# A change to a kernel

A Trainium2 kernel in raw Bass. Each change is traced through the code before it is run; then its result is given, and at the end why.

## The inputs

The reference program's inputs, by name, type and shape:

~~~text
L0_attn_x: float32 [8, 256, 128]
L0_attn_W_w: float32 [3072, 128]
L0_attn_W_b: float32 [3072]
L0_attn_out_w: float32 [128, 1024]
L0_attn_out_b: float32 [128]
L0_ffn_weight: float32 [128, 128]
L1_attn_in_proj_w: float32 [4, 512, 128]
L1_attn_conv_w: float32 [4, 256, 1, 4]
L1_attn_conv_b: float32 [4, 256]
L1_attn_x_proj_w: float32 [4, 40, 256]
L1_attn_dt_proj_w: float32 [4, 256, 8]
L1_attn_dt_proj_b: float32 [4, 256]
L1_attn_A_log: float32 [4, 256, 16]
L1_attn_D_skip: float32 [4, 256]
L1_attn_out_proj_w: float32 [4, 128, 256]
L1_attn_ln_w: float32 [4, 128]
L1_attn_ln_b: float32 [4, 128]
L1_attn_fnorm_w: float32 [128]
L1_attn_fnorm_b: float32 [128]
L1_ffn_router_w: float32 [16, 128]
L1_ffn_router_bias: float32 [16]
L1_ffn_up_proj: float32 [16, 128, 64]
L1_ffn_gate_proj: float32 [16, 128, 64]
L1_ffn_down_proj: float32 [16, 64, 128]
L1_ffn_sh_gate: float32 [128, 128]
L1_ffn_sh_up: float32 [128, 128]
L1_ffn_sh_down: float32 [128, 128]
L2_attn_wq_lin: float32 [128, 128]
L2_attn_bq_lin: float32 [128]
L2_attn_wk_lin: float32 [128, 128]
L2_attn_bk_lin: float32 [128]
L2_attn_wv_lin: float32 [128, 128]
L2_attn_bv_lin: float32 [128]
L2_attn_wq_loc: float32 [128, 128]
L2_attn_bq_loc: float32 [128]
L2_attn_wk_loc: float32 [128, 128]
L2_attn_bk_loc: float32 [128]
L2_attn_wv_loc: float32 [128, 128]
L2_attn_bv_loc: float32 [128]
L2_attn_wo: float32 [128, 128]
L2_attn_bo: float32 [128]
L2_attn_wg1: float32 [384, 128]
L2_attn_bg1: float32 [128]
L2_attn_wg2: float32 [128, 128]
L2_attn_bg2: float32 [128]
L2_attn_rel_bias: float32 [129, 16]
L2_attn_ln_g: float32 [128]
L2_attn_ln_b: float32 [128]
L2_ffn_router_w: float32 [128, 16]
L2_ffn_router_b: float32 [16]
L2_ffn_w1: float32 [16, 128, 256]
L2_ffn_b1: float32 [16, 256]
L2_ffn_w2: float32 [16, 256, 128]
L2_ffn_b2: float32 [16, 128]
L3_attn_Wqg: float32 [128, 1280]
L3_attn_Wkv: float32 [128, 1280]
L3_attn_Wout: float32 [1024, 128]
L3_ffn_qweights: int32 [6, 128, 128]
L3_ffn_scales: float32 [6, 128, 8]
L3_ffn_biases: float32 [6, 128]
L3_ffn_lora_a: float32 [6, 32, 128]
L3_ffn_lora_b: float32 [6, 128, 32]
L3_ffn_ln_gamma: float32 [3, 128]
L3_ffn_ln_beta: float32 [3, 128]
~~~

## The kernel

This version passes the check below. Parts that the changes do not touch are left out, as marked.

~~~python
from contextlib import ExitStack
import numpy as np
import concourse.bass as bass
from concourse import mybir
F32 = mybir.dt.float32
BF16 = mybir.dt.bfloat16
I32 = mybir.dt.int32
U32 = mybir.dt.uint32
ALU = mybir.AluOpType
ACT = mybir.ActivationFunctionType
AX_X = mybir.AxisListType.X
P = 128
B, S = 8, 256
TS = S // P
W = TS * P
EPS = 1e-5
PACKS = {
    "a0": dict(ffn=128, wq=1024, wk=1024, wv=1024, wo=1024, bq=8, bk=8, bv=1024, bo=128),
    "m1": dict(rw=16, rb=32, up=1024, gate=1024, down=1024, shg=128, shu=128, shd=128),
    "mb": {f"{n}{l}": c for l in range(4) for n, c in dict(
        taps=1024, inx=256, inz=256, cb=2, xp=80, dtw=256, alog=32, dsk=2,
        outw=256, lnw=1, lnb=1).items()},
# ... lines 23 to 49 left out
    K.live_sems = []
# ... lines 51 to 71 left out
def norm_vector(K, N, dve, link, src, n, before=None):
# ... lines 73 to 97 left out
def norm_pool(K, N, pool, n):
    pool.wait_ge(N.stats, n + 1)
    pool.sem_inc(N.pool, 1)
# ... lines 101 to 103 left out
def norm_tensor(K, N, pe, n, dst):
    pe.wait_ge(N.xn, n + 1)
    for j in range(TS):
        i = pe.transpose(dst[:, j * P:(j + 1) * P], N.out[:, j * P:(j + 1) * P], K.ident[:, :])
    i.then_inc(N.xt, 1)
def stage_signed_ffn(K, tag):
    nc = K.nc
    with ExitStack() as scope:
        K.scope = scope
# ... lines 113 to 116 left out
        link_s, xnt_ready, prod, done = make_sems(K, tag, "dve_chain xnt_ready product_ready seq_done")
        with nc.Block() as block:
            K.start_loads(block, tag)
            @block.vector
            def _(dve):
                dve.sem_inc(done, 1)
# ... lines 123 to 127 left out
                with dve.Fori(0, B) as s:
                    link = chain(dve, link_s)
                    norm_vector(K, N, dve, link, lambda j: K.x[:, bass.ds(s * W + j * P, P)], s)
# ... lines 131 to 133 left out
                    xs = K.x[:, bass.ds(s * W, W)]
                    dve.scalar_tensor_tensor(xs, K.ps[1][:, 0:W], 0.5, xs, ALU.mult, ALU.add).then_inc(done, 1)
# ... lines 136 to 140 left out
            def _(pe):
                pe.wait_ge(K.consts_ready, K.N_CONST)
                with pe.Fori(0, B) as s:
                    norm_tensor(K, N, pe, s, K.ps[0])
                    pe.wait_ge(xnt_ready, s + 1)
                    pe.wait_ge(done, s + 1)
# ... lines 147 to 150 left out
def over_sequences(eng, slot, slots, tail):
    def main(now, last, nxt):
        for i in range(slots):
            slot(i, now, last, nxt)
# ... lines 155 to 159 left out
    for i in range(tail):
        slot(i, None, (B - 1, 1), None)
# ... lines 162 to 164 left out
def stage_softmax_attention(K, tag):
# ... lines 166 to 168 left out
    with ExitStack() as scope:
        K.scope = scope
# ... lines 171 to 182 left out
        (link_s, xnt_ready, v_ps, v_ready, qk_ps, qk_ready, sc_ready, max_ready, exp_ready, normed,
         pt_ps, pt_ready, av_ps, ot_ready, y_ps, done) = make_sems(
# ... lines 185 to 193 left out
        with nc.Block() as block:
            K.start_loads(block, tag)
            @block.vector
            def _(dve):
                for sem in (qk_ready, done):
                    dve.sem_inc(sem, 1)
                dve.sem_inc(ot_ready, 2)
# ... lines 201 to 212 left out
                def prepare(i, s, q):
                    xs = lambda j: K.x[:, bass.ds(s * W + j * P, P)]
                    if i == STATS:
                        link = chain(dve, link_s)
                        for j in range(TS):
                            k = dve.bn_stats(N.bn[:, j, :], xs(j))
# ... lines 219 to 222 left out
                    if i == APPLY:
                        dve.wait_ge(N.rstd, s + 1)
                        for j in range(TS):
                            k = dve.tensor_scalar(N.out[:, j * P:(j + 1) * P], xs(j), N.mv[:, j, 0:1],
# ... lines 227 to 233 left out
                def slot(i, now, last, nxt):
# ... lines 235 to 251 left out
                    if last and i == ADD:
                        s, q = last
                        link = chain(dve, link_s)
                        for j in range(TS):
                            xj = K.x[:, bass.ds(s * W + j * P, P)]
# ... lines 257 to 259 left out
                        xs = K.x[:, bass.ds(s * W, W)]
                        dve.tensor_tensor(xs, K.ps[7][:, 0:W], xs, ALU.add).then_inc(done, 1)
# ... lines 262 to 277 left out
                over_sequences(dve, slot, G, TAIL)
# ... lines 279 to 283 left out
            def _(act):
                act.sem_inc(exp_ready, 2)
                act.sem_inc(pt_ready, 2)
                def slot(i, now, last, nxt):
# ... lines 288 to 298 left out
                    if at:
                        s, q, p = at
                        act.wait_ge(av_ps, s * G + p + 1)
                        for h in (2 * p, 2 * p + 1):
                            act.wait_ge(pt_ps, s * H + h + 5)
                            act.activation(probst[:, h % 4, :, :], K.ps[4 + h % 2][:, :], ACT.Copy).then_inc(pt_ready, 1)
                over_sequences(act, slot, G, 1)
            @block.tensor
            def _(pe):
                pe.sem_inc(pt_ps, 4)
                pe.sem_inc(av_ps, 2)
# ... lines 310 to 322 left out
                def transposed_input(s, free):
                    pe.wait_ge(done, free)
                    norm_tensor(K, N, pe, s, K.ps[7])
                def slot(i, now, last, nxt):
# ... lines 327 to 346 left out
                    if at:
                        s, q, p = at
                        for h in (2 * p, 2 * p + 1):
                            pe.wait_ge(normed, s * H + h + 1)
                            pe.wait_ge(pt_ready, s * H + h + 1)
                            for c in range(TS):
                                for t in range(TS):
                                    k = pe.transpose(K.ps[4 + h % 2][:, c * S + t * P:c * S + (t + 1) * P],
                                                     probs[:, h % 4, t, c * P:(c + 1) * P], K.ident[:, :])
# ... lines 356 to 390 left out
                over_sequences(pe, slot, G, TAIL)
# ... lines 392 to 449 left out
def route_tensor_transpose(K, R, pe, s):
    pe.wait_ge(R.comb, s + 1)
    for j in range(TS):
        i = pe.transpose(K.ps[1][0:E, W + j * P:W + (j + 1) * P], R.out[:, j, :], K.ident[:, :])
# ... lines 454 to 462 left out
def stage_gated_experts(K, tag):
    nc = K.nc
    G = E // 2
    with ExitStack() as scope:
        K.scope = scope
# ... lines 468 to 474 left out
        (link_s, xnt_ready, gu_ps, silu_ready, c_ps, gated_ready, hid_ready, y_ps, done, down_done, zeroed) = make_sems(
# ... lines 476 to 490 left out
        with nc.Block() as block:
            K.start_loads(block, tag)
            @block.vector
            def _(dve):
                dve.sem_inc(done, 1)
# ... lines 496 to 499 left out
                def prepare(s, n):
                    xs = lambda j: K.x[:, bass.ds(s * W + j * P, P)]
                    if n == STATS:
                        norm_stats(N, dve, xs)
                    if n == APPLY:
                        norm_apply(N, dve, xs, s)
# ... lines 506 to 508 left out
                def main(s, more):
# ... lines 510 to 512 left out
                    for n, g in enumerate(ORDER):
# ... lines 514 to 518 left out
                        if g == G:
                            link(i)
                            dve.sem_inc(gated_ready, 1)
                            dve.sem_inc(hid_ready, 1)
# ... lines 523 to 531 left out
                    for j in range(TS):
                        xj = K.x[:, bass.ds(s * W + j * P, P)]
                        i = dve.scalar_tensor_tensor(xj, K.ps[6 + j][:, 0:P], 0.5, xj, ALU.mult, ALU.add)
                    i.then_inc(done, 1)
# ... lines 536 to 550 left out
            def _(pe):
# ... lines 552 to 556 left out
                def main(s, more):
                    pe.wait_ge(xnt_ready, s + 1)
                    pe.wait_ge(done, s + 1)
# ... lines 560 to 576 left out
                    for n in range(NG):
# ... lines 578 to 586 left out
                        if n == NG - 1:
                            pe.wait_ge(down_done, s * NG + NG)
                            pe.sem_inc(y_ps, 1)
# ... lines 590 to 592 left out
def stage_gelu_experts(K, tag):
    nc = K.nc
    with ExitStack() as scope:
        K.scope = scope
# ... lines 597 to 602 left out
        (link_s, xnt_ready, h_ps, gelu_ready, c_ps, hid_ready, y_ps, done, down_done) = make_sems(
# ... lines 604 to 614 left out
        with nc.Block() as block:
            K.start_loads(block, tag)
            @block.vector
            def _(dve):
                dve.sem_inc(done, 1)
# ... lines 620 to 623 left out
                def prepare(s, n):
                    xs = lambda j: K.x[:, bass.ds(s * W + j * P, P)]
                    if n == STATS:
                        norm_stats(N, dve, xs)
                    if n == APPLY:
                        norm_apply(N, dve, xs, s)
# ... lines 630 to 632 left out
                def main(s, more):
# ... lines 634 to 648 left out
                    for j in range(TS):
                        xj = K.x[:, bass.ds(s * W + j * P, P)]
                        i = dve.scalar_tensor_tensor(xj, K.ps[6 + j][:, 0:P], 0.5, xj, ALU.mult, ALU.add)
                    i.then_inc(done, 1)
# ... lines 653 to 671 left out
            def _(pe):
# ... lines 673 to 677 left out
                def main(s, more):
                    pe.wait_ge(xnt_ready, s + 1)
                    pe.wait_ge(done, s + 1)
# ... lines 681 to 717 left out
                    pe.sem_inc(y_ps, 1)
                over_sequences(pe, prepare, main)
def stage_state_space(K, tag):
    nc = K.nc
    L, NS, KC = 4, 16, 4
    C = 2
    with ExitStack() as scope:
        K.scope = scope
        sb = K.sb
        xm = sb(f"{tag}_xm", [P, B * W])
        aneg = sb(f"{tag}_a_neg", [P, L, C * NS])
        skip = sb(f"{tag}_skip_diagonal", [P, L, C, P])
        xpad = sb(f"{tag}_xn_padded", [P, 2, KC - 1 + S])
        xc = sb(f"{tag}_conv", [P, 2, C, S])
        zs = sb(f"{tag}_gate", [P, 2, C, S])
        dt = sb(f"{tag}_dt", [P, 2, C, S])
        du = sb(f"{tag}_dt_u", [P, 2, C, S])
        rows = sb(f"{tag}_bc_dt_rows", [64, S])
        va = sb(f"{tag}_dt_abs", [P, C, S])
        ve = sb(f"{tag}_dt_exp", [P, C, S])
        vl = sb(f"{tag}_dt_ln", [P, C, S])
        vu = sb(f"{tag}_dt_one_plus", [P, C, S])
        vw = sb(f"{tag}_dt_correction", [P, C, S])
        dbu = sb(f"{tag}_dbu", [P, 4, 2, C, S])
        h = sb(f"{tag}_state", [P, 4, 2, C, S])
        hc = sb(f"{tag}_state_c", [P, 4, 2, C, S])
        yg = sb(f"{tag}_y_gated", [P, C, S])
# ... lines 745 to 750 left out
        with nc.Block() as block:
            K.start_loads(block, tag)
            @block.vector
            def _(dve):
# ... lines 755 to 767 left out
                for l in range(L):
                    for c in range(C):
                        dve.tensor_scalar(skip[:, l, c, :], K.ident[:, :], field(K, "mb", f"dsk{l}")[:, c:c + 1], None,
# ... lines 771 to 774 left out
                for s in range(B):
                    for j in range(TS):
                        dve.tensor_scalar(xm[:, s * W + j * P:s * W + (j + 1) * P], K.x[:, s * W + j * P:s * W + (j + 1) * P],
# ... lines 778 to 789 left out
                        t = taps[:, k * 256:(k + 1) * 256]
                        pool.tensor_tensor(t, t, inx, ALU.mult)
            @block.scalar
            def _(act):
                act.wait_ge(K.loaded["mb"], 16)
                for l in range(L):
                    act.activation(aneg[:, l, :], field(K, "mb", f"alog{l}"), ACT.Exp).then_inc(exp_s, 1)
        clear_sems(K)
        state_space_layers(K, tag, dict(locals()))
        clear_sems(K)
        add_s, = make_sems(K, tag, "added")
        with nc.Block() as block:
            @block.vector
            def _(dve):
                dve.tensor_tensor(K.x[:, :], K.x[:, :], xm[:, :], ALU.add).then_inc(add_s, 1)
                dve.wait_ge(add_s, 1)
def state_space_layers(K, tag, m):
    nc = K.nc
    L, NS, KC, C = m["L"], m["NS"], m["KC"], m["C"]
    (xm, aneg, skip, xpad, xc, zs, dt, du, rows, va, ve, vl, vu, vw, dbu, h, hc, yg, spread) = (
        m[n] for n in "xm aneg skip xpad xc zs dt du rows va ve vl vu vw dbu h hc yg spread".split())
    NP = NS // 2
    BY_POOL = (3, 6)
    flat = lambda a: a.rearrange("p c t -> p (c t)")
    flat2 = lambda a: a.rearrange("p n c t -> p (n c t)")
    decay = lambda j: K.psum[:, (j % 2) * 1024:(j % 2) * 1024 + 1024]
    y_bank = lambda q: K.ps[4 + q]
    scratch = nc.dram_tensor(f"{tag}_bc_rows", (2 * NS, S), F32, kind="Internal").ap()
    with ExitStack() as scope:
        K.scope = scope
        N = Norm(K, tag)
        (dve_s, act_s, dve_hold, xn_ready, xin_ps, z_ps, xc_ready, z_ready, bc_ps, rows_ready, rows_out, dt_ps,
         abs_ready, exp_ready, ln_ready, part_ready, vw_ready, dt_ready, dup_ready, dus_ready, da_ready, dbu_dve, dbu_pool,
         h_ready, hc_ready, sum_done, yg_ready, out_ps, done) = make_sems(
            K, tag, "dve_chain act_chain dve_hold xn_ready conv_product gate_product conv_ready gate_ready "
                    "bc_product rows_ready rows_written dt_product abs_ready exp_ready ln_ready "
                    "one_plus_ready correction_ready dt_ready dtu_in_bank dtu_ready decay_ready dbu_by_vector "
                    "dbu_by_pool state_ready state_c_ready sum_issued y_gated_ready out_product unit_done")
        loaded = make_sems(K, tag, " ".join(f"spread_loaded{k}" for k in range(4)))
        f = lambda l, n: field(K, "mb", f"{n}{l}")
        def over_units(eng, slot, tail):
            at = lambda l, s, q: (l, s, q) if s < B else (l + 1, s - B, q) if l + 1 < L else None
            def main(l, s, q, last):
                for i in range(NP):
                    slot(i, (l, s, q), last, at(l, s + 1, 1 - q) if isinstance(s, int) else (l, s + 1, 1 - q),
                         at(l, s + 2, q) if isinstance(s, int) else (l, s + 2, q))
            for l in range(L):
                main(l, 0, 0, (l - 1, B - 1, 1) if l > 0 else None)
                with eng.Fori(0, 2) as pair:
                    for d in (1, 2):
                        main(l, pair * 2 + d, d % 2, (l, pair * 2 + (d - 1), 1 - d % 2))
                for s in range(5, B):
                    main(l, s, s % 2, (l, s - 1, 1 - s % 2))
            for i in range(tail):
                slot(i, None, (L - 1, B - 1, 1), None, None)
        def before_units(prepare):
            for i in range(NP):
                prepare(i, None, (0, 0, 0))
            for i in range(NP):
                prepare(i, (0, 0, 0), (0, 1, 1))
        both = lambda a: a.unsqueeze(1).broadcast_to([P, 2, C, S])
        b_rows = lambda j: spread[:, j // 2, 2 * (j % 2):2 * (j % 2) + 2, :].unsqueeze(2).broadcast_to([P, 2, C, S])
        c_rows = lambda j: spread[:, j // 2, 4 + 2 * (j % 2):4 + 2 * (j % 2) + 2, :].unsqueeze(2).broadcast_to([P, 2, C, S])
        pool_count = lambda u, j: u * len(BY_POOL) + BY_POOL.index(j) + 1
        dve_count = lambda u, j: u * (NP - len(BY_POOL)) + [n for n in range(NP) if n not in BY_POOL].index(j) + 1
        with nc.Block() as block:
            @block.sync
            def _(sp):
                for u in range(L * B):
                    sp.wait_ge(rows_ready, u + 1)
                    if u:
                        for k in range(4):
                            sp.wait_ge(loaded[k], u * 16)
                    sp.dma_start(scratch, rows[0:2 * NS, :]).then_inc(rows_out, 16)
                    sp.wait_ge(rows_out, u * 16 + 16)
                    for k in range(4):
                        if u:
                            sp.wait_ge(hc_ready, u * NP - NP + 2 * k + 2)
                        src = scratch.rearrange("(k r) t -> k (r t)", k=4)[k:k + 1, :].broadcast_to([P, 8 * S])
                        sp.dma_start(spread[:, k, :, :], src).then_inc(loaded[k], 16)
# ... lines 870 to 876 stand in the diff
                        a = s + l * B
                        xs = lambda t: xm[:, bass.ds(s * W + t * P, P)]
                    if after and i == 2:
                        link = chain(dve, dve_s)
                        if l > 0:
                            dve.wait_ge(done, a - B + 3)
                        for t in range(TS):
                            k = dve.bn_stats(N.bn[:, t, :], xs(t))
                        link(k)
                        for t in range(TS):
                            k = dve.bn_aggr(N.mv[:, t, :], N.bn[:, t, :])
                        k.then_inc(N.stats, 1)
                    if nxt and i == 4:
                        b = nxt[1] + nxt[0] * B
                        link = chain(dve, dve_s)
                        dve.wait_ge(part_ready, b + 1)
                        link(dve.scalar_tensor_tensor(vw[:, :, :], vu[:, :, :], -1.0, ve[:, :, :], ALU.add, ALU.subtract))
                        dve.scalar_tensor_tensor(flat(vw[:, :, :]), K.ps[7][:, :], 0.0, flat(vw[:, :, :]), ALU.max,
                                                 ALU.subtract).then_inc(vw_ready, 1)
                    if after and i == 4:
                        dve.wait_ge(N.rstd, a + 1)
                        for t in range(TS):
                            k = dve.scalar_tensor_tensor(N.out[:, t * P:(t + 1) * P], xs(t), N.mv[:, t, 0:1],
                                                         N.rs[:, t:t + 1].broadcast_to([P, P]),
                                                         ALU.subtract, ALU.mult)
                        k.then_inc(N.xn, 1)
                def input_term(u, j):
                    if j not in BY_POOL:
                        dve.wait_ge(loaded[j // 2], u * 16 + 16)
                        if not (isinstance(u, int) and u * NP + j < 4):
                            dve.wait_ge(h_ready, u * NP + j - 1)
# ... lines 908 to 919 stand in the diff
                        dve.wait_ge(sum_done, (s + l * B) * NP + NP)
                        dve.tensor_tensor(flat(yg[:, :, :]), y_bank(q)[:, :], flat(zs[:, q, :, :]),
                                          ALU.mult).then_inc(yg_ready, 1)
                    if now:
                        l, s, q = now
                        u = s + l * B
                        g = u * NP + i
                        if i + 1 < NP:
                            input_term(u, i + 1)
                        if i in BY_POOL:
                            dve.wait_ge(dbu_pool, pool_count(u, i))
                        else:
                            dve.wait_ge(dbu_dve, dve_count(u, i))
                        if not (isinstance(u, int) and g < 4):
                            dve.wait_ge(hc_ready, g - 3)
                        dve.wait_ge(da_ready, g + 1)
# ... lines 936 to 953 stand in the diff
                    if after and i == 3:
                        norm_pool(K, N, pool, after[1] + after[0] * B)
                    if nxt and i == 5:
                        l, s, q = nxt
                        b = s + l * B
                        pool.wait_ge(ln_ready, b + 1)
                        pool.wait_ge(vw_ready, b + 1)
                        pool.tensor_tensor(dt[:, q, :, :], vl[:, :, :], vw[:, :, :], ALU.add).then_inc(dt_ready, 1)
                        pool.wait_ge(dt_ready, b + 1)
                        pool.tensor_tensor(du[:, q, :, :], dt[:, q, :, :], xc[:, q, :, :], ALU.mult).then_inc(dus_ready, 1)
                def slot(i, now, last, nxt, after):
                    at = lagged(i, 1, NP, now, last)
                    if at:
                        l, s, q, j = at
                        u = s + l * B
                        g = u * NP + j
                        pool.wait_ge(loaded[j // 2], u * 16 + 16)
                        if not (isinstance(u, int) and g < 4):
                            pool.wait_ge(sum_done, g - 3)
                        pool.wait_ge(h_ready, g + 3)
                        pool.tensor_tensor(hc[:, j % 4, :, :, :], h[:, j % 4, :, :, :], c_rows(j),
                                           ALU.mult).then_inc(hc_ready, 1)
                    if now and i + 2 in BY_POOL:
                        l, s, q = now
                        u = s + l * B
                        g = u * NP + i + 2
                        pool.wait_ge(dus_ready, u + 1)
                        pool.wait_ge(loaded[(i + 2) // 2], u * 16 + 16)
                        if not (isinstance(u, int) and g < 4):
                            pool.wait_ge(h_ready, g - 1)
                        pool.tensor_tensor(dbu[:, (i + 2) % 4, :, :, :], both(du[:, q, :, :]), b_rows(i + 2),
                                           ALU.mult).then_inc(dbu_pool, 1)
                    prepare(i, nxt, after)
                before_units(prepare)
                over_units(pool, slot, 1)
            @block.scalar
            def _(act):
                def prepare(i, nxt, after):
                    if nxt:
                        l, s, q = nxt
                        b = s + l * B
                    if nxt and i == 1:
                        act.wait_ge(bc_ps, b + 1)
                        if not (isinstance(b, int) and b == 0):
                            act.wait_ge(rows_out, b * 16)
                        act.activation(rows[0:40, :], K.ps[7][0:40, 0:S], ACT.Copy).then_inc(rows_ready, 1)
                    if nxt and i == 2:
                        act.wait_ge(dt_ps, b + 1)
                        act.activation(flat(va[:, :, :]), K.ps[7][:, :], ACT.Abs).then_inc(abs_ready, 1)
                        act.wait_ge(abs_ready, b + 1)
                        act.activation(ve[:, :, :], va[:, :, :], ACT.Exp, scale=-1.0).then_inc(exp_ready, 1)
                    if nxt and i == 3:
                        act.wait_ge(exp_ready, b + 1)
                        act.activation(vu[:, :, :], ve[:, :, :], ACT.Identity, bias=K.ones[:, 0:1]).then_inc(part_ready, 1)
                        act.wait_ge(part_ready, b + 1)
                        act.activation(vl[:, :, :], vu[:, :, :], ACT.Ln).then_inc(ln_ready, 1)
                    if after:
                        l, s, q = after
                        a = s + l * B
                    if after and i == 5:
                        act.wait_ge(N.xt, a + 1)
                        act.activation(xpad[:, q, KC - 1:KC - 1 + S], K.ps[7][:, 0:S], ACT.Identity,
                                       bias=f(l, "lnb"), scale=f(l, "lnw")).then_inc(xn_ready, 1)
                    if after and i == 7:
                        act.wait_ge(xin_ps, a + 1)
                        for c in range(C):
                            k = act.activation(xc[:, q, c, :], K.ps[7][:, c * S:(c + 1) * S], ACT.Silu,
                                               bias=f(l, "cb")[:, c:c + 1])
                        k.then_inc(xc_ready, 1)
                    if nxt and i == 7:
                        q = nxt[2]
                        act.wait_ge(z_ps, b + 1)
                        act.activation(flat(zs[:, q, :, :]), y_bank(q)[:, :], ACT.Silu).then_inc(z_ready, 1)
                def decays(l, u, q, j):
                    g = u * NP + j
                    act.wait_ge(h_ready, g + 1)
                    for n in range(2):
                        for c in range(C):
                            o = n * C * S + c * S
                            k = c * NS + 2 * j + n
# ... lines 1034 to 1039 stand in the diff
                        u = s + l * B
                        if i + 1 < NP:
# ... lines 1042 to 1053 stand in the diff
                    if nxt:
                        l, s, q = nxt
                        b = s + l * B
                    if nxt and i == 0:
                        pe.wait_ge(xc_ready, b + 1)
                        for c in range(C):
                            k = pe.matmul(K.ps[7][0:40, 0:S], f(l, "xp")[:, c * 40:(c + 1) * 40],
                                          xc[:, q, c, :], start=(c == 0), stop=(c == C - 1))
                        k.then_inc(bc_ps, 1)
                    if nxt and i == 2:
                        pe.wait_ge(rows_ready, b + 1)
                        for c in range(C):
                            k = pe.matmul(K.ps[7][:, c * S:(c + 1) * S], f(l, "dtw")[32:41, c * P:(c + 1) * P],
                                          rows[32:41, :], start=True, stop=True)
                        k.then_inc(dt_ps, 1)
                    if after and i == 5:
                        a = after[1] + after[0] * B
                        if nxt:
                            pe.wait_ge(vw_ready, a)
                        norm_tensor(K, N, pe, a, K.ps[7])
                    if nxt and i == 5:
                        pe.wait_ge(done, b + 1)
                        for c in range(C):
                            k = pe.matmul(y_bank(q)[:, c * S:(c + 1) * S], f(l, "inz")[:, c * P:(c + 1) * P],
                                          xpad[:, q, KC - 1:KC - 1 + S], start=True, stop=True)
                        k.then_inc(z_ps, 1)
                    if after and i == 6:
                        l, s, q = after
                        pe.wait_ge(xn_ready, s + l * B + 1)
                        for c in range(C):
                            for t in range(KC):
                                k = pe.matmul(K.ps[7][:, c * S:(c + 1) * S],
                                              f(l, "taps")[:, t * 256 + c * P:t * 256 + (c + 1) * P],
                                              xpad[:, q, t:t + S], start=(t == 0), stop=(t == KC - 1))
                        k.then_inc(xin_ps, 1)
                def slot(i, now, last, nxt, after):
                    at = lagged(i, 2, NP, now, last)
                    if at:
                        l, s, q, j = at
                        u = s + l * B
                        if j == 0:
                            pe.wait_ge(z_ready, u + 1)
                        pe.wait_ge(hc_ready, u * NP + j + 1)
                        for n in range(2):
                            k = pe.matmul(y_bank(q)[:, :], K.ident[:, :], flat(hc[:, j % 4, n, :, :]),
                                          start=(j == 0 and n == 0), stop=(j == NP - 1 and n == 1))
                        k.then_inc(sum_done, 1)
                        if j == 0:
                            for c in range(C):
                                pe.matmul(y_bank(q)[:, c * S:(c + 1) * S], skip[:, l, c, :], xc[:, q, c, :],
                                          start=False, stop=False)
                    if last and i == 2:
# ... lines 1106 to 1114 stand in the diff
                over_units(pe, slot, 3)
def stage_window_linear_attention(K, tag):
    nc = K.nc
    H, DH = 16, 8
    G = H // 4
    HALF = 32
    KW = P + HALF
    KEY0 = (0, S - KW)
    BAND0 = (HALF, 0)
    BW = P + 2 * HALF
    LW = P + 1
    CW = P + H
    SCALE = float(np.float32(1.0 / np.sqrt(DH)))
    with ExitStack() as scope:
        K.scope = scope
        sb = K.sb
        N = Norm(K, f"{tag}_a")
        M = Norm(K, f"{tag}_b")
        ht = sb(f"{tag}_ht", [P, 2, W])
        band = field(K, "a2", "band").rearrange("p (h j) -> p h j", h=H)
        compact = sb(f"{tag}_compact", [P, G, CW])
        bqs = sb(f"{tag}_bq_scaled", [P, 1])
        bgh = sb(f"{tag}_bg2_half", [P, 1])
        qexp = sb(f"{tag}_qexp", [P, S])
        qmax = sb(f"{tag}_qmax", [P, S])
        ql = sb(f"{tag}_ql", [P, S])
        kvo = sb(f"{tag}_k_v_ones", [P, TS, 2 * P + 1])
        kexp = sb(f"{tag}_kexp", [P, TS, P])
        kl = sb(f"{tag}_kl", [P, TS, P])
        kvs = sb(f"{tag}_kv_ksum", [P, LW])
        den = sb(f"{tag}_den", [P, TS])
        dinv = sb(f"{tag}_dinv", [P, TS])
        lin = sb(f"{tag}_lin", [P, 2, TS, P])
        blocks = sb(f"{tag}_row_blocks", [P, G, 4])
        rows_of = sb(f"{tag}_rows_of_group", [P, G])
        bkm = sb(f"{tag}_bk_masked", [P, G])
        qc = sb(f"{tag}_q", [P, 2, S])
        km = sb(f"{tag}_k_masked", [P, 2, G, S])
        va = sb(f"{tag}_v_window", [P, 2, TS, H, 32])
        sc = sb(f"{tag}_scores", [P, 4, TS, KW])
        mn = sb(f"{tag}_negated_max", [P, H, TS])
        pr = sb(f"{tag}_probs", [P, 4, TS, S])
        pt = sb(f"{tag}_probst", [P, 8, TS, S])
        osb = sb(f"{tag}_out_rows", [P, G, S])
        winv = sb(f"{tag}_winv", [P, TS, H])
        win = sb(f"{tag}_win", [P, TS, P])
        lwt = sb(f"{tag}_lin_win_t", [P, 2, S])
        g1 = sb(f"{tag}_gate1", [P, S])
        gate = sb(f"{tag}_gate", [P, S])
        diff = sb(f"{tag}_diff", [P, S])
        gd = sb(f"{tag}_gate_diff", [P, S])
        ot = sb(f"{tag}_out_t", [P, S])
        (dve_s, pool_s, dve_hold, pool_hold, blocks_made, va_clear, pr_clear, masked, ht_ready, ql_ps, qm_ready, qexp_ready, kv_ps, kv_ready, kmin_ready, kexp_ready,
         kl_ready, ql_ready, kvs_ps, kvs_ready, lin_ps, lin_ready, qk_ps, qk_ready, sc_ps, max_ready, exp_ready,
         pt_ps, pt_act, pt_dve, o_ps, o_ready, comp_ps, win_ready, lw_ps, lwt_ready, diff_ready, g1_ps, g1_ready, g2_ps,
         gate_ready, ot_ready, y_ps, x_ready, done) = make_sems(
            K, tag, "dve_chain pool_chain dve_hold pool_hold row_blocks v_window_cleared probs_cleared band_masked ht_ready ql_product qmin_ready qexp_ready kv_product "
                    "kv_ready kmin_ready kexp_ready kl_ready ql_ready kv_sum_product kv_sum_ready lin_product lin_ready "
                    "qk_product qk_ready scores_product max_ready exp_ready probst_product probst_by_scalar "
                    "probst_by_vector out_product out_ready compact_product win_ready lin_win_product lin_win_ready "
                    "diff_ready gate1_product gate1_ready gate2_product gate_ready mix_ready y_product x_ready seq_done")
        f = lambda n: field(K, "a2", n)
        at, _ = pack_offset("a2", "wkl")
        wkv = K.pack["a2"][:, at:at + 3 * P]
        at, _ = pack_offset("a2", "bkl")
        bkv = K.pack["a2"][:, at:at + 2 * P]
        TAIL = 15
        BY_DVE = tuple(h for h in range(H) if h % 8 in (1, 4, 6))
        BY_ACT = tuple(h for h in range(H) if h not in BY_DVE)
        def wait_copied(eng, s, h):
            if h < 0:
                s, h = s - 1, h + H
            if isinstance(s, int) and s < 0:
                return
            for heads, sem in ((BY_DVE, pt_dve), (BY_ACT, pt_act)):
                if h in heads:
                    eng.wait_ge(sem, s * len(heads) + heads.index(h) + 1)
        with nc.Block() as block:
            K.start_loads(block, tag)
            @block.vector
            def _(dve):
                dve.sem_inc(exp_ready, 4)
                dve.sem_inc(o_ps, 2)
# ... lines 1198 to 1207 left out
                dve.sem_inc(blocks_made, 1)
# ... lines 1209 to 1217 left out
                def prepare(i, s, q):
                    if i == 2:
                        xs = lambda j: K.x[:, bass.ds(s * W + j * P, P)]
                        statistics(N, xs, chain(dve, dve_s))
                        if not (isinstance(s, int) and s == 0):
                            dve.wait_ge(x_ready, s)
                        norm_apply(N, dve, xs, s)
# ... lines 1225 to 1245 left out
                def slot(i, now, last, nxt):
                    if now:
# ... lines 1248 to 1251 left out
                        dve.sem_inc(dve_hold, 1)
# ... lines 1253 to 1280 left out
                    if last and i == 13:
                        s, q = last
                        xs = K.x[:, bass.ds(s * W, W)]
                        dve.wait_ge(x_ready, s + 1)
                        dve.wait_ge(y_ps, s + 1)
                        dve.tensor_tensor(xs, K.ps[6][:, 0:W], xs, ALU.add).then_inc(done, 1)
# ... lines 1287 to 1297 left out
                over_sequences(dve, slot, H, TAIL)
            @block.gpsimd
            def _(pool):
# ... lines 1301 to 1321 left out
                pool.sem_inc(masked, 1)
                def prepare(i, s, q):
                    if i == 2:
                        norm_pool(K, N, pool, s)
                    if i == 4:
                        link = chain(pool, pool_s)
                        pool.wait_ge(M.stats, s + 1)
                        pool.sem_inc(pool_hold, 1)
# ... lines 1330 to 1335 left out
                    if i == 8:
                        link = chain(pool, pool_s)
                        xs = K.x[:, bass.ds(s * W, W)]
                        pool.wait_ge(N.xn, s + 1)
                        pool.sem_inc(pool_hold, 1)
                        link(pool.tensor_tensor(xs, xs, N.out[:, :], ALU.add))
                        xs = xs.rearrange("p (t e) -> p t e", t=TS)
                        pool.tensor_tensor(xs, xs, f("bo").unsqueeze(1).broadcast_to([P, TS, P]), ALU.add).then_inc(x_ready, 1)
                    if i == 13:
                        pool.wait_ge(qexp_ready, s + 1)
                        if not (isinstance(s, int) and s == 0):
                            pool.wait_ge(lin_ps, s)
                        pool.tensor_tensor(ql[:, :], qmax[:, :], qexp[:, :], ALU.add).then_inc(ql_ready, 1)
                def slot(i, now, last, nxt):
# ... lines 1350 to 1353 left out
                    if last and i == 11:
# ... lines 1355 to 1357 left out
                        pool.sem_inc(pool_hold, 1)
# ... lines 1359 to 1366 left out
                over_sequences(pool, slot, H, TAIL)
            @block.scalar
            def _(act):
# ... lines 1370 to 1389 left out
                def slot(i, now, last, nxt):
                    at = lagged(i, 7, H, now, last)
                    if at and at[2] % 4 == 0:
                        s, q, h = at
                        act.wait_ge(o_ps, s * G + h // 4 + 3)
                        act.activation(osb[:, h // 4, :], K.ps[6][:, 0:S], ACT.Copy).then_inc(o_ready, 1)
# ... lines 1396 to 1410 left out
                    if at and at[2] in BY_ACT:
# ... lines 1412 to 1414 left out
                        act.activation(pt[:, h % 8, :, :], K.ps[4 + h % 2][:, :].rearrange("p (c k) -> p c k", c=TS),
                                       ACT.Copy).then_inc(pt_act, 1)
                    if last and i == 6:
                        act.wait_ge(lw_ps, last[0] + 1)
                        act.activation(lwt[:, :, :], K.ps[7][:, :].rearrange("p (c k) -> p c k", c=2),
                                       ACT.Copy).then_inc(lwt_ready, 1)
# ... lines 1421 to 1424 left out
                over_sequences(act, slot, H, TAIL)
            @block.tensor
            def _(pe):
                pe.sem_inc(pt_ps, 4)
# ... lines 1429 to 1448 left out
                def slot(i, now, last, nxt):
                    if now:
# ... lines 1451 to 1454 left out
                        if i % 4 == 0:
                            if not (isinstance(s, int) and s == 0 and g == 0):
# ... lines 1457 to 1478 left out
                    if last and i == 6:
# ... lines 1480 to 1483 left out
                        for n, src in enumerate((lin[:, q, :, :], win[:, :, :])):
                            for t in range(TS):
                                k = pe.transpose(K.ps[7][:, n * S + t * P:n * S + (t + 1) * P], src[:, t, :], K.ident[:, :])
# ... lines 1487 to 1494 left out
                    if at:
# ... lines 1496 to 1498 left out
                        for c in range(TS):
                            for t in range(TS):
                                k = pe.transpose(K.ps[4 + h % 2][:, c * S + t * P:c * S + (t + 1) * P],
                                                 pr[:, h % 4, t, c * P:(c + 1) * P], K.ident[:, :])
                        k.then_inc(pt_ps, 1)
                    at = lagged(i, 6, H, now, last)
                    if at and at[2] % 4 == 0:
# ... lines 1506 to 1515 left out
                        if g == 2 and last:
                            pe.wait_ge(done, last[0] + 1)
# ... lines 1518 to 1552 left out
                over_sequences(pe, slot, H, TAIL)
def stage_quantised_ffn(K, tag):
    nc = K.nc
    NB, U = 3, 4
    with ExitStack() as scope:
        K.scope = scope
# ... lines 1559 to 1576 left out
        with nc.Block() as block:
            K.start_loads(block, tag)
            @block.vector
            def _(dve):
# ... lines 1581 to 1588 left out
                with dve.Fori(0, B // U) as s:
# ... lines 1590 to 1602 left out
                    xt = lambda u: lambda j: K.x[:, bass.ds((s * U + u) * W + j * P, P)]
# ... lines 1604 to 1609 left out
                    for b in range(NB):
                        e = s * (NB * U) + b * U
                        for u in range(U):
# ... lines 1613 to 1617 left out
                            dve.sem_inc(y_sb, 1)
# ... lines 1619 to 1627 left out
                    for u in range(U):
                        dve.wait_ge(h_ready, s * NL + NB * U + u + 1)
                        xs = K.x[:, bass.ds((s * U + u) * W, W)]
                        link(dve.scalar_tensor_tensor(xs, hcur[:, u, :], 0.5, xs, ALU.mult, ALU.add))
            @block.gpsimd
            def _(pool):
                pool.wait_ge(K.loaded["f3"], 16)
                with pool.Fori(0, B // U) as s:
                    pool.sem_clear(pool_s)
                    count = [0]
                    def rsqrt(u, e):
                        pool.wait_ge(stats, e + 1)
                        pool.sem_inc(pool_hold, 1)
# ... lines 1641 to 1656 left out
            def _(act):
                act.wait_ge(K.loaded["f3"], 16)
                with act.Fori(0, B // U) as s:
                    for b in range(NB):
                        e = s * (NB * U) + b * U
                        for u in range(U):
                            act.wait_ge(ht_ps, e + u + 1)
                            act.activation(ht[:, u, :], K.ps[0 + u % 2][:, 0:W], ACT.Copy).then_inc(ht_ready, 1)
# ... lines 1665 to 1669 left out
            def _(pe):
# ... lines 1671 to 1677 left out
                with pe.Fori(0, B // U) as s:
                    for b in range(NB):
                        e = s * (NB * U) + b * U
                        for u in range(U):
# ... lines 1682 to 1684 left out
                            for j in range(TS):
                                i = pe.transpose(K.ps[0 + u % 2][:, j * P:(j + 1) * P], hcur[:, u, j * P:(j + 1) * P],
                                                 K.ident[:, :])
# ... lines 1688 to 1696 left out
                        for u in range(U):
# ... lines 1698 to 1700 left out
                            for j in range(TS):
                                i = pe.transpose(K.ps[4 + u % 2][:, j * P:(j + 1) * P], yn[:, u, j * P:(j + 1) * P],
                                                 K.ident[:, :])
# ... lines 1704 to 1712 left out
def stage_squared_relu_attention(K, tag):
# ... lines 1714 to 1717 left out
    with ExitStack() as scope:
        K.scope = scope
# ... lines 1720 to 1749 left out
        (dve_s, pool_s, rows_made, xnt_ready, qk_ps, qk_sq, qk_sb, nrm_ps, v_ps, v_sq, v_sb, v_summed, guarded, nv_ready,
         nkv_ready, roots, scale_ready, g_ps, silu_ready, g_ready, sc_ps, rel_act, rel_dve, at_ready, o_ps, o_sq, og_ready,
         on_ready, oroot, n_ready, th_ready, fac_ready, scaled, ot_ps, ot_ready, y_ps, done) = make_sems(
# ... lines 1753 to 1765 left out
        with nc.Block() as block:
            K.start_loads(block, tag)
            @block.vector
            def _(dve):
                dve.sem_inc(done, 1)
                dve.sem_inc(o_ps, 4)
# ... lines 1772 to 1774 left out
                def prepare(i, s, q):
                    xs = lambda j: K.x[:, bass.ds(s * W + j * P, P)]
                    if i == 0:
                        link = chain(dve, dve_s)
                        for j in range(TS):
                            k = dve.bn_stats(N.bn[:, j, :], xs(j))
# ... lines 1781 to 1784 left out
                    if i == 1:
                        norm_apply(N, dve, xs, s)
# ... lines 1787 to 1818 left out
                def slot(i, now, last, nxt):
# ... lines 1820 to 1849 left out
                    if last and i == 15:
                        s, q = last
                        dve.wait_ge(y_ps, s + 1)
                        xs = K.x[:, bass.ds(s * W, W)]
                        dve.tensor_tensor(xs, K.ps[7][:, 0:W], xs, ALU.add).then_inc(done, 1)
# ... lines 1855 to 1858 left out
                over_sequences(dve, slot, H, TAIL)
            @block.gpsimd
            def _(pool):
                pool.sem_inc(at_ready, 4)
# ... lines 1863 to 1869 left out
                def slot(i, now, last, nxt):
# ... lines 1871 to 1887 left out
                over_sequences(pool, slot, H, 9)
            @block.scalar
            def _(act):
                act.sem_inc(og_ready, 2)
                act.sem_inc(on_ready, 2)
# ... lines 1893 to 1917 left out
                def slot(i, now, last, nxt):
# ... lines 1919 to 1943 left out
                    if last and 9 <= i < 13:
                        s, q = last
                        n = i - 9
                        if n == 0 and not (isinstance(s, int) and s == 0):
                            act.wait_ge(y_ps, s)
                        act.wait_ge(ot_ps, s * 4 + n + 1)
                        act.activation(outt[:, 2 * n:2 * n + 2, :].rearrange("p c t -> p (c t)"), K.ps[t_bank[n]][:, :],
                                       ACT.Copy).then_inc(ot_ready, 1)
# ... lines 1952 to 1955 left out
                over_sequences(act, slot, H, TAIL)
            @block.tensor
            def _(pe):
# ... lines 1959 to 1961 left out
                def prepare(i, s, q):
                    first = isinstance(s, int) and s == 0
# ... lines 1964 to 1967 left out
                    if i in (3, 4):
                        c = i - 3
                        bank = K.ps[qk_bank[c]]
                        if c == 0:
                            pe.wait_ge(xnt_ready, s + 1)
                            if not (isinstance(s, int) and s < 2):
                                pe.wait_ge(done, s - 1)
# ... lines 1975 to 2004 left out
                def slot(i, now, last, nxt):
                    if now and i % 4 == 0:
# ... lines 2007 to 2010 left out
                        if not (isinstance(s, int) and s == 0 and g == 0):
# ... lines 2012 to 2019 left out
                    if last and 9 <= i < 13:
# ... lines 2021 to 2029 left out
                        for c in range(2):
                            for t in range(TS):
                                k = pe.transpose(K.ps[t_bank[n]][:, c * S + t * P:c * S + (t + 1) * P],
                                                 og[:, q, n, t, c * P:(c + 1) * P], K.ident[:, :])
# ... lines 2034 to 2062 left out
                over_sequences(pe, slot, H, TAIL)
# ... lines 2064 to 2071 left out
def build(nc, aps, out, stages=tuple(STAGES)):
    K = Core()
    K.nc = nc
# ... lines 2075 to 2077 left out
    with ExitStack() as ctx:
        K.sem_scope = ctx.enter_context(ExitStack())
        K.live_sems = []
        K.scope = ctx
        K.sb = lambda name, shape, dt=F32: K.scope.enter_context(nc.sbuf_tensor(name, shape, dt))
        K.psum = ctx.enter_context(nc.psum_tensor("banks", [P, 8 * 512], F32))
        K.ps = [K.psum[:, i * 512:(i + 1) * 512] for i in range(8)]
        K.x = K.sb("x", [P, B * W])
        K.ident = K.sb("identity", [P, P])
        K.neg_half = K.sb("neg_half", [P, 8])
        K.neg_one = K.sb("neg_one", [P, 1])
        K.ones = K.sb("ones", [P, P])
        K.quad = K.sb("quadrant_ones", [P, 4])
        K.iota16 = K.sb("iota16", [P, E])
        K.sel64 = K.sb("select_64", [PARTS, E * 64], BF16)
        K.sel = K.sb("select", [96, 32 * P], BF16)
        K.qw = K.sb("qweights", [P, 6 * P], I32)
# ... lines 2095 to 2099 left out
        K.pack = {p: region[REGION[p]] for p in used}
        K.loaded = {p: ctx.enter_context(nc.semaphore(f"loaded_{p}")) for p in used}
        K.loaded_x, K.loaded_q, K.consts_ready, K.const_chain, K.stored = (
            ctx.enter_context(nc.semaphore(n)) for n in
            ("loaded_x", "loaded_q", "consts_ready", "const_chain", "stored"))
        K.N_CONST = 1
# ... lines 2106 to 2112 left out
        K.start_loads = start_loads
        with nc.Block() as block:
# ... lines 2115 to 2123 left out
            def _(pool):
# ... lines 2125 to 2137 left out
                link(pool.memset(K.ident[:, :], 0.0))
                link(pool.affine_select(out=K.ident[:, :], in_=K.ident[:, :], compare_op=ALU.not_equal, fill=1.0,
# ... lines 2140 to 2150 left out
                pool.sem_inc(K.consts_ready, 1)
# ... lines 2152 to 2159 left out
def host_arrays(i):
# ... lines 2161 to 2182 left out
    for l in range(4):
# ... lines 2184 to 2189 left out
        mb.update({f"{k}{l}": v for k, v in dict(
            taps=rows(a["conv_w"][:, 0, :].T), inx=a["in_proj_w"][:256].T, inz=a["in_proj_w"][256:].T,
            cb=cols(a["conv_b"], 2), xp=kpm(xp), dtw=dtw,
            alog=kpm(a["A_log"]), dsk=cols(a["D_skip"], 2), outw=kpm(a["out_proj_w"].T),
# ... lines 2194 to 2235 left out
~~~

## The check

Each version is built for the chip and then run in the instruction-level simulator with its race detector on. The run must end, and the outputs must be finite and agree with the reference within bounds. A version can fail by a data race, a semaphore race, a deadlock, NaN or inf, wrong values, a read of memory that it has not written, or a refusal by the build. The simulator fills memory that was never written with NaN and refuses most reads of bytes that still belong to an earlier tile.

## Change 1, to the kernel above

~~~diff
--- before.py
+++ after.py
@@ -870,7 +870,6 @@
             @block.vector
             def _(dve):
                 dve.sem_inc(h_ready, 2)
-                dve.sem_inc(done, 2)
                 def prepare(i, nxt, after):
                     if after and i in (2, 4):
                         l, s, q = after
@@ -908,12 +907,6 @@
                         dve.wait_ge(dup_ready, u + 1)
                         dve.tensor_tensor(dbu[:, j % 4, :, :, :], both(K.ps[6][:, :].rearrange("p (c t) -> p c t", c=C)),
                                           b_rows(j), ALU.mult).then_inc(dbu_dve, 1)
-                def input_scale(u, q):
-                    dve.wait_ge(dt_ready, u + 1)
-                    if not (isinstance(u, int) and u == 0):
-                        dve.wait_ge(dbu_dve, u * (NP - len(BY_POOL)))
-                    dve.tensor_tensor(K.ps[6][:, :], flat(dt[:, q, :, :]), flat(xc[:, q, :, :]),
-                                      ALU.mult).then_inc(dup_ready, 1)
                 def slot(i, now, last, nxt, after):
                     if last and i == 2:
                         l, s, q = last
@@ -936,18 +929,11 @@
                         dve.tensor_tensor_scan(flat2(h[:, i % 4, :, :, :]), decay(i), flat2(dbu[:, i % 4, :, :, :]), 0.0,
                                                ALU.mult, ALU.add).then_inc(h_ready, 1)
                         if nxt and i + 1 == NP:
-                            input_scale(u + 1, 1 - q)
                             input_term(u + 1, 0)
-                    if last and i == 4:
-                        l, s, q = last
-                        dve.wait_ge(out_ps, s + l * B + 1)
-                        xs = xm[:, bass.ds(s * W, W)]
-                        dve.tensor_tensor(xs, y_bank(q)[:, 0:W], xs, ALU.add).then_inc(done, 1)
                     prepare(i, nxt, after)
                 before_units(prepare)
-                input_scale(0, 0)
                 input_term(0, 0)
-                over_units(dve, slot, 5)
+                over_units(dve, slot, 3)
             @block.gpsimd
             def _(pool):
                 def prepare(i, nxt, after):
@@ -1034,6 +1020,11 @@
                             i = act.activation(decay(j)[:, o + 1:o + S], dt[:, q, c, 1:S], ACT.Exp,
                                                scale=aneg[:, l, k:k + 1])
                     i.then_inc(da_ready, 1)
+                def input_scale(u, q):
+                    act.wait_ge(dus_ready, u + 1)
+                    if not (isinstance(u, int) and u == 0):
+                        act.wait_ge(dbu_dve, u * (NP - len(BY_POOL)))
+                    act.activation(K.ps[6][:, :], flat(du[:, q, :, :]), ACT.Copy).then_inc(dup_ready, 1)
                 def slot(i, now, last, nxt, after):
                     if now:
                         l, s, q = now
@@ -1042,12 +1033,18 @@
                             decays(l, u, q, i + 1)
                         elif nxt:
                             act.wait_ge(dt_ready, u + 2)
+                            input_scale(u + 1, 1 - q)
                             decays(nxt[0], u + 1, 1 - q, 0)
+                    if last and i == 4:
+                        l, s, q = last
+                        act.wait_ge(out_ps, s + l * B + 1)
+                        act.activation(xm[:, bass.ds(s * W, W)], y_bank(q)[:, 0:W], ACT.Copy).then_inc(done, 1)
                     prepare(i, nxt, after)
                 before_units(prepare)
                 act.wait_ge(dt_ready, 1)
+                input_scale(0, 0)
                 decays(0, 0, 0, 0)
-                over_units(act, slot, 0)
+                over_units(act, slot, 5)
             @block.tensor
             def _(pe):
                 def prepare(i, nxt, after):
@@ -1106,9 +1103,11 @@
                         l, s, q = last
                         pe.wait_ge(yg_ready, s + l * B + 1)
                         for t in range(TS):
+                            pe.matmul(y_bank(q)[:, t * P:(t + 1) * P], K.ident[:, :],
+                                      xm[:, bass.ds(s * W + t * P, P)], start=True, stop=False)
                             for c in range(C):
                                 k = pe.matmul(y_bank(q)[:, t * P:(t + 1) * P], yg[:, c, t * P:(t + 1) * P],
-                                              f(l, "outw")[:, c * P:(c + 1) * P], start=(c == 0), stop=(c == C - 1))
+                                              f(l, "outw")[:, c * P:(c + 1) * P], start=False, stop=(c == C - 1))
                         k.then_inc(out_ps, 1)
                     prepare(i, nxt, after)
                 before_units(prepare)
~~~

### Trace

1. The diff, hunk by hunk.
 - Hunk 1 (vector start): drops `dve.sem_inc(done, 2)`. Semaphore `done`.
 - Hunk 2: drops DVE `input_scale`, which wrote `K.ps[6]` and incremented `dup_ready`.
 - Hunk 3: drops the DVE calls to `input_scale`, drops the residual add (waits `out_ps`, writes `xm`, increments `done`), and cuts the tail from 5 to 3.
 - Hunk 4: adds ACT `input_scale`, copying `du[:, q]` into `K.ps[6]`, waiting `dus_ready` and `dbu_dve`, incrementing `dup_ready`.
 - Hunk 5: ACT calls it; at `last and i == 4` ACT copies `y_bank(q)[:, 0:W]` into `xm` and increments `done`; ACT tail goes from 0 to 5.
 - Hunk 6: PE adds an identity matmul of `xm` with `start=True` before the out products, which now all have `start=False`.

2. Hunk 1. Does anything still give `done` its starting value? The starts of the sync, vector, gpsimd, scalar and tensor functions are all printed. The vector one keeps `dve.sem_inc(h_ready, 2)`. The scalar, gpsimd and tensor ones go straight from the `def` line to `def prepare`. The sync one increments only `rows_out` and `loaded`. The only remaining increment of `done` is ACT's `.then_inc(done, 1)` at `last and i == 4`. `make_sems` is left out, but `h_ready` shows the convention: `decays` waits `h_ready, g + 1`, so with g = 0 it needs 1 before any scan has run, and the explicit `sem_inc(h_ready, 2)` supplies it. Semaphores therefore start from zero.

3. Who waits on `done`?
 - PE, `nxt and i == 5`: `pe.wait_ge(done, b + 1)`.
 - DVE, `after and i == 2`, l > 0: `dve.wait_ge(done, a - B + 3)`.
 Unit numbers: the first layer-1 unit has a = 8, so DVE wants 3, meaning 2 given at the start plus unit 0 finished. PE for b = 2 wants 3, again unit 0 finished, which is what frees bank `y_bank(0)`. For b = 0 and b = 1 the wants are 1 and 2, met only by the initial 2. The thresholds were not lowered by the diff.

4. PE first trips. `before_units(prepare)` runs `prepare(i, None, (0, 0, 0))` for i = 0..7: the transpose for unit 0 at i = 5 and the conv product at i = 6. Next comes `prepare(i, (0, 0, 0), (0, 1, 1))`: i = 0 issues the bc product, i = 2 the dt product. At i = 5 `pe.wait_ge(vw_ready, 1)` is met by DVE at its i = 4, and the transpose for unit 1 follows. Then `pe.wait_ge(done, 1)` with `done` = 0.

5. Can `done` reach 1 meanwhile? ACT's increment is at slot 4 of the unit after unit 0, behind `act.wait_ge(out_ps, 1)`. `out_ps` is incremented by PE in `slot` with `last and i == 2`, inside `over_units`, which PE issues only after `before_units` ends. PE's stream is stopped in `before_units`. The increment needs the wait to pass first, so this is a cycle.

6. Where do the others stop? ACT in `before_units` at `nxt and i == 7` waits `z_ps, 1`, which PE gives only after the `done` wait. ACT therefore never reaches `input_scale(0, 0)`. DVE passes `before_units` and stops in `input_term(0, 0)` at `dve.wait_ge(dup_ready, 1)`. Pool finishes its dt and du work (`dus_ready` = 1) and stops on `h_ready` in `over_units`: slot 1 has a `lagged` item with g = 0 wanting `h_ready >= 3`, and the scan that gives it never runs. Sync stops at k = 0..3 loads done and `rows_ready, 2`. Every engine is blocked.

7. The remaining places, briefly. Is the ACT write of `K.ps[6]` legal? It is fp32; the Trainium skill (PSUM page) lets ScalarE write 4-byte dtypes to PSUM. `du` is ordered by `dus_ready, u + 1`. The overwrite of the bank waits for all 6 DVE inputs of each earlier unit through `dbu_dve, u * 6`. DVE's last such input, j = 7, is issued at slot 6, before ACT's slot 7 needs it. This closes.

8. With the DVE `out_ps` wait gone, can `yg` of unit u+1 overwrite `yg` of u while PE reads it? DVE waits `sum_done, (u + 1) * NP + NP`. PE issues that sum after the out product of u (slot 2 of unit u+1), and the Trainium skill's TensorE page says MATMULs complete in program order. That closes.

9. The PE accumulation. For t = 0, the identity matmul with `start=True` clears the bank's bits and writes columns 0..127; the two out products add. For t = 1, `start=True` clears the bits of the whole bank, but t = 0 is complete and only its bits are lost, not its data. Columns 128..255 then accumulate correctly. The result is `xm` plus the product, so an ACT copy replaces the add properly. PE's `xm` read of layer l+1 comes after its earlier `done` wait. ACT's overwrite of `xm` waits `out_ps`, after both reads.

10. Tails. ACT with 5 reaches i = 4 for the last unit. DVE with 3 reaches i = 2 for `yg`. PE keeps 3, enough for its out product at i = 2. These agree.

11. Weighing. The moved arithmetic and its ordering close where printed. The lost initial 2 on `done` does not: PE waits for 1 before the first gate product, and the sole increment lies downstream of that same wait. The cycle holds on every schedule and is met before any of the moved instructions runs. No new access is reached that could race or give wrong values earlier. The forecast is a deadlock in the prologue of `state_space_layers`.

Verdict before the run: it deadlocks (chance of passing: 2 in 100).

### Result

The version deadlocked.

~~~text
DeadlockException: Deadlock detected!
simulate(): machine quiescent with 45 timeline(s) still parked — deadlock:
  core 0 I-10069: parked on SemWait { wait: SyncWait { sync_type: semaphore, id: 216, ant_name: Some("mam_unit_done"), wait_mode: sem_ge_imm, wait_value: Some(1), wait_reg: None }, receive_overhead_ns: 29 }
  core 0 I-3773: parked on SemWait { wait: SyncWait { sync_type: semaphore, id: 197, ant_name: Some("mam_rows_ready"), wait_mode: sem_ge_imm, wait_value: Some(2), wait_reg: None }, receive_overhead_ns: 0 }
  core 0 I-4263: parked on SemWait { wait: SyncWait { sync_type: semaphore, id: 206, ant_name: Some("mam_dtu_in_bank"), wait_mode: sem_ge_imm, wait_value: Some(1), wait_reg: None }, receive_overhead_ns: 7 }
[cut]
~~~

## Trying a fix

Steps 2 to 6 found it: `mam_unit_done` at 1 is PE's `done` wait for b = 0, `mam_rows_ready` at 2 is sync, `mam_dtu_in_bank` at 1 is DVE; the list is cut. The lost 2 belongs on ACT, which now increments `done`.

~~~diff
--- before.py
+++ after.py
@@ -975,4 +975,5 @@
             @block.scalar
             def _(act):
+                act.sem_inc(done, 2)
                 def prepare(i, nxt, after):
                     if nxt:
~~~

Units 0 and 1 pass on the 2; unit 2 wants 3, which ACT gives at slot 4, before PE's slot 5 needs it. ACT's `out_ps` wait rests on PE's slot 2, so no new cycle appears. All increments of `done` stand on one engine, in order. The moved copy and identity matmul run for the first time, so a hidden race or numeric fault remains possible; the printed orderings make a pass likely. Chance of passing: 86 in 100.

The patched version passed the check.

The pass confirms that the returned 2 ends the deadlock, and shows no second fault in the moved copy and the identity matmul; the patched version was not run on a chip. It cures the fault and keeps the whole change, adding no wait. The deleted `dve.sem_inc(done, 2)` at DVE's start is another place to restore the 2, untested.

## Why change 1 failed

A wait met only by an increment that lies behind it needs an initial credit, a lower count or a guard that skips it, for the units that have no predecessor. Banks 4 and 5 are free for b = 0 and b = 1, so the credit is 2. Before the change, DVE gave both this credit and the completions. The rule comes from the code's own counts. A chip would hang too, since the Trainium skill's page on debugging hangs lists unsatisfiable semaphore waits as a cause. Not run on a chip.

The trace in hindsight. The verdict's forecast was right. Step 5 decided it, resting on steps 2 and 3.

Step 6 is false where it says "ACT in `before_units` at `nxt and i == 7` waits `z_ps, 1`". At i = 7 the `after` block comes first, so ACT stops at `act.wait_ge(xin_ps, a + 1)` with a = 1, wanting 2. PE issues that conv product at i = 6, behind its blocked wait at i = 5. The cycle is unchanged.

Step 2 inferred the zero start from `h_ready`, because `make_sems` is left out; the parked wait bears it out. Steps 7 to 10 describe code that the patched version keeps, so its pass supports them in the simulator only.

To carry over. When a change moves or drops an increment, check that the first waits on that semaphore can still be met, by an increment that does not lie behind them, an initial credit, a lower count or a guard, by evaluating every wait on it for the first units, prologue included.
